# A change to a kernel

A Trainium2 kernel in raw Bass. Each change is traced through the code before it is run; then its result is given, and at the end why.

## The inputs

From the reference program:

~~~python
kernel_name = 'mk_hybrid_d1_jaxref_r8_848a8b'
~~~

The reference program's inputs, by name, type and shape:

~~~text
L0_attn_a_x: float32 [4, 512, 256]
L0_attn_a_Wq: float32 [256, 256]
L0_attn_a_bq: float32 [256]
L0_attn_a_Wk: float32 [64, 256]
L0_attn_a_bk: float32 [64]
L0_attn_a_Wv: float32 [64, 256]
L0_attn_a_bv: float32 [64]
L0_attn_a_Wo: float32 [256, 256]
L0_attn_a_bo: float32 [256]
L0_attn_b_Wq: float32 [256, 256]
L0_attn_b_Wk: float32 [256, 256]
L0_attn_b_Wv: float32 [256, 256]
L0_attn_b_Wo: float32 [256, 256]
L0_attn_b_lambda_q1: float32 [8]
L0_attn_b_lambda_k1: float32 [8]
L0_attn_b_lambda_q2: float32 [8]
L0_attn_b_lambda_k2: float32 [8]
L0_attn_b_subln_weight: float32 [16]
L0_ffn_Wg: float32 [16, 256]
L0_ffn_W1: float32 [16, 176, 256]
L0_ffn_W3: float32 [16, 176, 256]
L0_ffn_W2: float32 [16, 256, 176]
L0_ffn_Ws1: float32 [352, 256]
L0_ffn_Ws3: float32 [352, 256]
L0_ffn_Ws2: float32 [256, 352]
~~~

## The kernel

This version passes the check below. Parts that the changes do not touch are left out, as marked.

~~~python
from contextlib import ExitStack
import math
import numpy as np
import concourse.bass as bass
from concourse import mybir
F32 = mybir.dt.float32
BF16 = mybir.dt.bfloat16
I32 = mybir.dt.int32
ACT = mybir.ActivationFunctionType
ALU = mybir.AluOpType
X = mybir.AxisListType.X
ds = bass.ds
P = 128
B, T, E = 4, 512, 256
TB = T // P
NT = B * TB
CE = E // P
G = 8
# ... lines 19 to 36 left out
RING = 8
SCALE = float(D) ** -0.5
# ... lines 39 to 41 left out
NE, INTER, SHARED = 16, 176, 352
TOPK = 4
TH = NT // 2
NJ = 72
PLAIN = 64
MIXED = NJ - PLAIN
MIX = tuple(range(29, NJ, 6))
MR = 4
MIX_AT = (8, 16, 26, 34) + tuple(j + 12 for j in MIX[:4])
ROUND = 1.5 * 2 ** 23
HALF = P // 2
NP = NJ + MIXED
ROWS = NT * P
# ... lines 55 to 68 stand in the diff
assert EARLY * P <= EARLY_T * P * TOPK - NE * (P - 1)
SCH = [(0, 128), (128, 128), (256, 96)]
# ... lines 71 to 80 left out
def build(nc, ins, out):
    ctx = ExitStack()
    with ctx:
        def sb(name, shape, dt=F32):
            return ctx.enter_context(nc.sbuf_tensor(name, shape, dt))
        def sem(name):
            return ctx.enter_context(nc.semaphore(name))
        x_sb = sb("x_sb", [P, NT, E])
        y_sb = sb("y_sb", [P, NT, EW])
        o_v = 2 * G * NT * 32
        o_p = o_v + G * NT * 34
        o_x = CE * NE * 2 * INTER
        o_s = o_x + NT * E
        o_g = o_s + 2 * CE * SHARED + 3 * E
        o_w = o_g + XR * EW
        arena = sb("arena", [P, max(o_p + RING * 1024, o_w + 1792 + 2 * INTER)])
        px = arena[:, 0:2048].rearrange("p (i t) -> p i t", i=4)
        pswap = arena[:, 2048:4096].rearrange("p (i t) -> p i t", i=4)
        parts = arena[:, 4096:7168].bitcast(BF16).rearrange("p (i a t) -> p i a t", i=4, a=3)
        rot = arena[:, 7168:8192].rearrange("p (a t) -> p a t", a=2)
        v_all = arena[:, o_v:o_p].rearrange("p (g t c) -> p g t c", g=G, t=NT)
        p_ring = arena[:, o_p:o_p + RING * 1024].rearrange("p (r c) -> p r c", r=RING)
        w13 = arena[:, 0:o_x].rearrange("p (c e i) -> p c e i", c=CE, e=NE)
        xnT_all = arena[:, o_x:o_s].rearrange("p (c t) -> p c t", c=CE)
# ... lines 105 to 112 stand in the diff
        hs2 = hs[:, 256:384].rearrange("p (h i) -> p h i", h=2)
        hsT = arena[:, o_w + 1408:o_w + 1792].rearrange("p (c t) -> p c t", c=3)
        gate = arena[:, o_w + 1792:o_w + 1792 + 2 * INTER].rearrange("p (h i) -> p h i", h=2)
        spare = arena[:, o_w:o_w + 2048]
# ... lines 117 to 122 left out
        def part(start, width):
            return scratch[:, start:start + width]
        oT_sb = part(960, T)
# ... lines 126 to 142 left out
        rs = sb("rs", [P, 2, TB * 16])
        xn = sb("xn", [P, TB, E])
# ... lines 145 to 151 stand in the diff
        bv = sb("bv", [P, 64])
        bo = sb("bo", [P, E])
# ... lines 154 to 161 stand in the diff
        sx = part(256, TH * NE).rearrange("p (t e) -> p t e", t=TH)
        slot = part(384, NT * NE).rearrange("p (t e) -> p t e", t=NT)
        s1 = part(640, 3 * TH).rearrange("p (a t) -> p a t", a=3)
        gm = part(664, TH * 4).rearrange("p (t g) -> p t g", t=TH)
        g4 = part(696, 2 * TH * 16).rearrange("p (a t i j) -> p a t i j", a=2, t=TH, i=4)
        g1 = part(952, 3 * TH * 4).rearrange("p (a t g) -> p a t g", a=3, t=TH)
        tot = part(1256, 8 * NE).rearrange("p (a e) -> p a e", a=8)
        own = part(1384, 3 * NE).rearrange("p (a e) -> p a e", a=3)
        own1 = part(1432, 8)
        nt = part(1048, 4 * NE).rearrange("p (a e) -> p a e", a=4)
        slot_f = part(1112, NT * TOPK).rearrange("p (t k) -> p t k", t=NT)
        ord1 = part(1176, 4 * NE).rearrange("p (a e) -> p a e", a=4)
        ordc = part(1240, 8)
        pick = part(1256, NT * TOPK * NE).rearrange("p (t k e) -> p t k e", t=NT, k=TOPK)
        top_i = part(2280, TH * 8).bitcast(mybir.dt.uint32).rearrange("p (t k) -> p t k", t=TH)
        top_f = part(2344, TH * TOPK).rearrange("p (t k) -> p t k", t=TH)
        top = sb("top", [P, NT, 8])
# ... lines 179 to 189 stand in the diff
        place1 = sb("place1", [P, 2, 2 * MIXED], BF16)
        mix = [part(MIX_W * i, MIX_W) for i in range(2)] + [y_flat[:, MIX_W * i:MIX_W * i + MIX_W] for i in range(2)]
        zero = hw[:, 0, 0:EW]
# ... lines 193 to 199 stand in the diff
        o_ps = ctx.enter_context(nc.psum_tensor("o_ps", [P, 512], F32))
        t_ps = ctx.enter_context(nc.psum_tensor("t_ps", [P, 512], F32))
        t_bf = t_ps[:, :].bitcast(BF16)
        ident_f = c_f[:, 0:128]
        o = 128
        low4 = c_f[:, o:o + 16]
        low16 = c_f[:, o + 16:o + 272]
        o += 272
        tiles_i = c_f[:, o:o + NP]
        tiles_1 = c_f[:, o + NP:o + NP + 2 * MIXED]
# ... lines 210 to 218 stand in the diff
        ident_b = c_b[:, 0:128]
        mask_h = c_b[:, 384:640]
        upper = c_b[:, 640:768]
        ones = c_b[:, 768:896]
        def out_ps(t):
            return st_ps[:, t % 2, t // 2 % 2 * 512:t // 2 % 2 * 512 + E]
        def logits_ps(hf):
            return s_ps[:, hf, 256 * hf:256 * hf + TH * NE]
        S = {}
        def sm(name):
            if name not in S:
                S[name] = sem(name)
            return S[name]
# ... lines 232 to 238 left out
        def first_units(s, b, k):
            if s == "a":
                first = (0, 1, 2, 3, 4, 5, 6, 7, 8, 9, 10, 11, 12, 14, 15, 16, 18)
                k += 8 * (b - 2)
                return range(first[k], first[k + 1]) if k >= 0 else range(0)
            spread = (0, 2, 3, 5, 6, 8, 9, 10, 12)
            late = (0, 0, 0, 0, 0, 0, 2, 4, 6)
            if b < 2:
                return range(0) if b == 0 else range(late[k], late[k + 1])
# ... lines 248 to 257 left out
        def mix_w2(i):
            return mix[i][:, 2 * CE * INTER:2 * CE * INTER + E]
        def mix_late(i):
            return mix[i][64:64 + INTER - P, 2 * CE * INTER + E:MIX_W]
# ... lines 262 to 268 stand in the diff
        def past(f, n):
            return n if f == "h" else 0
# ... lines 271 to 274 left out
        def turned(s, kind, t):
            return turns.index((kind, t)) + 1 + ahead(s, len(turns))
        def turn_ps(kind, t):
            return t_ps if turns.index((kind, t)) % 2 == 0 else o_ps
        block = ctx.enter_context(nc.Block())
        x_d = ins["x"].rearrange("b (t p) e -> p (b t) e", p=P)
        out_d = out.rearrange("b (t p) e -> p (b t) e", p=P)
# ... lines 282 to 297 left out
        def sp_stacks(sp, s, m, name):
            b, g = m // G, m % G
            for par in range(2):
# ... lines 301 to 310 left out
                for r, rows in ((0, 24), (24, 16), (40, 8)):
                    sp.dma_start(dst[r:r + rows], k[0:rows]).then_inc(sm(name), 16)
        def sp_store_parts(sp, s, b):
            n = BLOCKS[s]
            for i in range(n):
                sp.wait_ge(sm(s + "_lo"), n * b + i + 1)
                if i % 2 == 0:
                    q = q_d[s][b, i // 2].rearrange("a p t -> p a t")
                    for part, a, m in ((0, 0, 3), (1, 3, 2), (2, 5, 1)):
                        sp.dma_start(q[:, a:a + m], parts[:, i, part].unsqueeze(1).to_broadcast([P, m, T]))\
# ... lines 321 to 323 left out
        def sp_attn(sp, s):
# ... lines 325 to 343 left out
            for n in range(SLOT_N - G):
                if n % 4 == 3:
                    sp_move_maxima(sp, s, (n + 1) // 4)
                sp.wait_ge(sm("t_st_done"), 5 * n + 5 + ahead(s, UNITS * SLOT_N))
                sp_stacks(sp, s, n + G, f"in{n % 2}")
# ... lines 349 to 359 stand in the diff
            n = f + "_w"
            sp.dma_start(ws13[:, 0], ins["ws1"].rearrange("(c p) n -> p c n", p=P)).then_inc(sm(n), 16)
# ... lines 362 to 364 left out
            for c in range(CE):
                sp.dma_start(w13[:, c], ins["w13"][c * P:(c + 1) * P]).then_inc(sm(n + "e"), 16)
                rows = min(P, INTER - c * P)
                sp.dma_start(w2[0:rows, c], ins["w2"][:, c * P:c * P + rows, :].rearrange("e p d -> p e d"))\
                    .then_inc(sm(n + "e"), 16)
        def sp_ffn_slots(sp, f):
            def load(j):
                q = j % XR
                if j not in MIX:
                    sp.dma_start(xg[:, q, :], x_slots[ds(row_of(j), P), :]).then_inc(sm(f"load{q}"), 16)
                    return
                sp.dma_start(xg[0:HALF, q, :], x_slots[ds(row_of(j), HALF), :]).then_inc(sm(f"load{q}"), 16)
                sp.dma_start(xg[HALF:P, q, :], x_slots[ds(row_of(NJ + MIX.index(j)), HALF), :]).then_inc(sm(f"load{q}"), 16)
            def second_weights(m):
                i = m % MR
                if m >= MR:
                    sp.wait_ge(sm("e_y_mm"), MIX[m - MR] + 1 + past(f, NJ))
                e = sp.value_load(tile_e[0:1, NJ + m:NJ + m + 1], min_val=0, max_val=NE - 1)
                for c in range(CE):
                    sp.dma_start(mix_w13(i)[:, c, :], ins["w13"][c * P:(c + 1) * P, ds(e, 1), :].rearrange("p a i -> p (a i)"))\
                        .then_inc(sm(f"mix{i}"), 16)
# ... lines 386 to 405 stand in the diff
                if j == EARLY:
                    for parity in range(2):
                        sp.wait_ge(sm(f"scat{parity}"), 16 * (NT * TOPK // 2) * (1 + past(f, 1)))
                load(j)
                if j in MIX_AT:
                    second_weights(MIX_AT.index(j))
# ... lines 412 to 416 left out
                    sp.dma_start(late2[:, p % WR, :], ins["w2"][ds(e, 1), P:INTER, :].rearrange("a p d -> p (a d)"))\
                        .then_inc(sm(f"wl{p % WR}"), 16)
# ... lines 419 to 429 stand in the diff
            sp.dma_start(c_f[:], ins["c_f"]).then_inc(sm("consts"), 16)
            for i in range(1, B):
                sp.dma_start(x_sb[:, 4 * i:4 * i + 4, :], x_d[:, 4 * i:4 * i + 4, :]).then_inc(sm(f"x_in{i}"), 16)
            sp.dma_start(y_flat[:, 0:896], ins["c_b"]).then_inc(sm("to_cast"), 16)
# ... lines 434 to 442 left out
            sp_ffn_back(sp, "f")
            sp_attn(sp, "b")
# ... lines 445 to 454 stand in the diff
                pool.tensor_tensor(px[:, i], px[:, i], pswap[:, i], ALU.add).then_inc(sm("a_sum"), 1)
            def rest(i):
# ... lines 457 to 497 left out
        def pool_combine(pool, n):
# ... lines 499 to 501 left out
            yv = y_sb[:, b * TB:(b + 1) * TB, 32 * g:32 * g + 32]
            pool.tensor_tensor(yv.rearrange("p t (h c) -> p t h c", h=2), o5[:, :, :, 0, :], o5[:, :, :, 1, :],
                               ALU.add).then_inc(sm("b_comb"), 1)
# ... lines 505 to 516 stand in the diff
                pool.wait_ge(sm("a_xn"), NT)
            pool.tensor_tensor(x_sb[:, t, :], x_sb[:, t, :], bo[:], ALU.add).then_inc(sm("a_bo"), 1)
# ... lines 519 to 541 left out
        def pool_ffn(pool, f):
            def scatter(n):
                t, k = n // TOPK, n % TOPK
                if n >= 2:
# ... lines 546 to 584 stand in the diff
            pool.memset(v_all[:, :, :, D:D + 1], 1.0).then_inc(sm("a_ones"), 1)
# ... lines 586 to 690 left out
        def act_seam(act, s, f):
# ... lines 692 to 694 left out
            def norm(t):
                if t in NORMS:
                    act.wait_ge(sm("e_rstd"), NORMS.index(t) + 1 + past(f, len(NORMS) - 1))
# ... lines 698 to 713 left out
        def act_ffn(act, f):
            for k in range(3 * B):
# ... lines 716 to 718 left out
                act.activation(sil[0:m, k % 2, :], st_ps[0:m, k % 2, 0:512], ACT.Silu).then_inc(sm("e_sil"), 1)
# ... lines 720 to 750 left out
        def dve_stats(dve, section, t):
            n = NT * section + t
            dve.bn_stats(bst[:, n % 2, :], x_sb[:, t, :]).then_inc(sm("st_chain"), 1)
            dve.wait_ge(sm("st_chain"), n + 1)
            dve.bn_aggr(mv[:, t, :], bst[:, n % 2, :]).then_inc(sm("stats"), 1)
# ... lines 756 to 812 left out
        def dve_piece_a(dve, b, k):
# ... lines 814 to 821 left out
            if k == 6 and b == 0:
                dve.wait_ge(sm("to_cast"), 16)
                dve.tensor_copy(c_b[:], y_flat[:, 0:896]).then_inc(sm("cast"), 1)
# ... lines 825 to 836 left out
        def dve_lambda_sums(dve):
# ... lines 838 to 840 left out
            dve.tensor_reduce(lam[:, 0:2], lamv[:].rearrange("p (a c) d -> p a c d", c=2)[:, :, 0, :], X, ALU.add)\
# ... lines 842 to 856 left out
        def dve_prologue(dve, s):
            if s == "a":
# ... lines 859 to 862 left out
                dve.wait_ge(sm("consts"), 16)
# ... lines 864 to 870 stand in the diff
                dve.wait_ge(sm("b_w"), 112)
                dve_lambda_sums(dve)
# ... lines 873 to 879 stand in the diff
                        dve_piece_a(dve, b, k)
# ... lines 881 to 890 left out
        def dve_max(dve, s, m, u, at):
            hp, h0 = m // 4, HG * (m % 4)
            pr0 = h0 // 2
            to = nm[:, hp % 2]
            src = pair_ps[:, at]
            dve.wait_ge(sm("t_s_done"), SPAIRS * m + u + 1 + ahead(s, SPAIRS * SLOT_N))
            if u < 2:
                dst = to[:, 3, :].rearrange("p (par pr) -> p par pr", par=2)[:, :, pr0 + u]
# ... lines 899 to 901 left out
            else:
                dst = to[:, 1, :].rearrange("p (par pr) -> p par pr", par=2)[:, :, pr0:pr0 + 2]
                src = src.rearrange("p a (j k) -> p a j k", j=2)
            dve.tensor_reduce(dst, src, X, ALU.max, negate=not 2 <= u < 4).then_inc(sm("t_max_done"), 1)
        def dve_maxima(dve, s, hp):
            def to(i):
                return nm[:, hp % 2, i, :].rearrange("p (par pr) -> p pr par", par=2)
            dve.wait_ge(sm("t_max_done"), (4 * hp + 4) * SPAIRS + ahead(s, SPAIRS * SLOT_N))
            dve.tensor_reduce(to(2), bm2[:, :, 0:3].rearrange("p (pr par) k -> p pr par k", par=2), X, ALU.max,
                              negate=True)
            dve.tensor_scalar(to(0), bm2[:, :, 3].rearrange("p (pr par) -> p pr par", par=2), -1.0, None, ALU.mult)\
# ... lines 913 to 965 left out
        def dve_prepare(dve, t):
            y = y_sb[:, t, 0:E].rearrange("p (h c) -> p h c", h=16)
            dve.tensor_tensor(y, y, ss[:, t, :].unsqueeze(2).to_broadcast([P, 16, 16]), ALU.mult).then_inc(sm("b_y"), 1)
# ... lines 969 to 975 left out
        def dve_out_x(dve, s, t):
# ... lines 977 to 979 left out
            dve.tensor_tensor(x_sb[:, t, :], x_sb[:, t, :], out_ps(t), ALU.add).then_inc(sm(s + "_out_x"), 1)
            dve.wait_ge(sm(s + "_out_x"), t + 1)
            dve_stats(dve, 1 if s == "a" else 3, t)
        def dve_seam(dve, s):
            if s == "b":
# ... lines 985 to 987 left out
                ch(dve.tensor_scalar(rs[:, 0], last, 1.0 / 16, EPS, ALU.mult, ALU.add))
# ... lines 989 to 1013 stand in the diff
                lg = logits_ps(hf).rearrange("p (t e) -> p t e", t=TH)
                dve.wait_ge(sm("e_lg"), hf + 1 + past(f, 2))
                ch(dve.tensor_reduce(s1[:, 0, :], lg, X, ALU.max))
                dve.tensor_tensor(sx[:], lg, s1[:, 0, :].unsqueeze(2).to_broadcast([P, TH, NE]), ALU.subtract)\
                    .then_inc(sm("e_sx"), 1)
            def scores(hf):
                w = sc[:, hf]
                dve.wait_ge(sm("e_sexp"), hf + 1 + past(f, 2))
                ch(dve.tensor_reduce(s1[:, 1, :], w, X, ALU.add))
                ch(dve.reciprocal(s1[:, 2, :], s1[:, 1, :]))
                ch(dve.tensor_tensor(w, w, s1[:, 2, :].unsqueeze(2).to_broadcast([P, TH, NE]), ALU.mult))
                ch(dve.tensor_reduce(gm[:], w.rearrange("p t (g e) -> p t g e", g=4), X, ALU.max))
                gj = gm[:].unsqueeze(2).to_broadcast([P, TH, 4, 4])
                gi = gm[:].unsqueeze(3).to_broadcast([P, TH, 4, 4])
                l4 = low4.unsqueeze(1).to_broadcast([P, TH, 16])
                f4 = g4[:, 1].rearrange("p t i j -> p t (i j)")
                ch(dve.tensor_tensor(g4[:, 0], gj, gi, ALU.is_gt))
                ch(dve.tensor_tensor(g4[:, 1], gj, gi, ALU.is_equal))
                ch(dve.tensor_tensor(f4, f4, l4, ALU.mult))
                ch(dve.tensor_tensor(g4[:, 0], g4[:, 0], g4[:, 1], ALU.add))
                ch(dve.tensor_reduce(g1[:, 0], g4[:, 0], X, ALU.add))
# ... lines 1035 to 1037 left out
                ch(dve.tensor_tensor(sv, w.rearrange("p t (g e) -> p t g e", g=4),
                                     g1[:, 1].unsqueeze(3).to_broadcast([P, TH, 4, 4]), ALU.mult))
                ch(dve.tensor_tensor(sv, sv, g1[:, 2].unsqueeze(3).to_broadcast([P, TH, 4, 4]), ALU.add))
            def choose(hf):
                n, half = 16 * (hf + past(f, 2)), slice(hf * TH, hf * TH + TH)
                for t in range(TH):
                    dve.max(top[:, hf * TH + t, :], sx[:, t, :]).then_inc(sm("e_top"), 1)
                dve.wait_ge(sm("e_top"), n + TH)
                for t in range(TH):
                    dve.max_index(top_i[:, t, :], top[:, hf * TH + t, :], sx[:, t, :]).then_inc(sm("e_top"), 1)
                dve.wait_ge(sm("e_top"), n + 2 * TH)
                ch(dve.tensor_copy(top_f[:], top_i[:, :, 0:TOPK]))
                sh = [P, TH, TOPK, NE]
                ch(dve.tensor_tensor(pick[:, half], top_f[:].unsqueeze(3).to_broadcast(sh),
                                     experts_i.unsqueeze(1).unsqueeze(1).to_broadcast(sh), ALU.is_equal))
# ... lines 1053 to 1070 left out
            def full_tiles():
                a, r = ord1, ordc
                kpre, single, end, pairs, first, last = (tot[:, i, :] for i in range(6))
# ... lines 1074 to 1095 left out
                ch(dve.tensor_reduce(r[:, 0:2], a[:, 2:4, :], X, ALU.add))
                ch(dve.tensor_scalar(r[:, 2:3], r[:, 0:1], float(NE - 1), -float(NE), ALU.min, ALU.add))
# ... lines 1098 to 1100 left out
            def pair_units():
                ch(dve.tensor_tensor(ord1[:, 2, :], ord1[:, 2, :], tot[:, 3, :], ALU.mult))
                ch(dve.tensor_reduce(own1[:, 6:7], ord1[:, 2, :], X, ALU.add))
                ch(dve.scalar_tensor_tensor(own1[:, 6:7], own1[:, 6:7], -2.0, lane_unit, ALU.mult, ALU.add))
                ch(dve.tensor_scalar(own1[:, 7:8], ordc[:, 0:1], float(NE), 1000.0, ALU.is_ge, ALU.mult))
            def singles():
                o1 = own1
                ch(dve.tensor_scalar(tot[:, 2, :], nt[:, 0, :], -1.0, None, ALU.add))
                ch(dve.tensor_tensor(own[:], tot[:, 0:3, :], ident_f[:, 0:NE].unsqueeze(1).to_broadcast([P, 3, NE]),
                                     ALU.mult))
                ch(dve.tensor_reduce(o1[:, 0:3], own[:], X, ALU.add))
# ... lines 1112 to 1117 left out
                dve.tensor_scalar(place1[:, 0, :], tiles_1, o1[:, 5:6], o1[:, 2:3], ALU.is_equal, ALU.mult)\
                    .then_inc(sm("e_place"), 1)
                dve.tensor_scalar(place1[:, 1, :], tiles_1, o1[:, 5:6], lane_expert, ALU.is_equal, ALU.mult)\
                    .then_inc(sm("e_place"), 1)
            def places():
# ... lines 1123 to 1125 left out
                ch(dve.tensor_scalar(r[:, 5:6], r[:, 4:5], float(EARLY), lane_late, ALU.min, ALU.subtract))
                ch(dve.tensor_scalar(r[:, 6:7], r[:, 4:5], float(EARLY), r[:, 3:4], ALU.is_lt, ALU.mult))
# ... lines 1128 to 1130 left out
                dve.tensor_scalar(place[:, 0, :], tiles_i, r[:, 7:8], own1[:, 6:7], ALU.is_equal, ALU.mult)\
                    .then_inc(sm("e_place"), 1)
# ... lines 1133 to 1140 stand in the diff
                ch(dve.tensor_scalar(tile_e[:], ps[:, NP:2 * NP], float(NE), float(NE - 1), ALU.add, ALU.min))
                ch(dve.tensor_scalar(region, ps[:, NP:2 * NP], float(REGION), float(EMPTY), ALU.mult, ALU.add))
                ch(dve.scalar_tensor_tensor(row, ps[:, 0:NP], float(HALF), region, ALU.mult, ALU.add))
                ch(dve.tensor_scalar(slot_id[:], row[:, 0:NJ], lane_slot[f], None, ALU.add))
                ch(dve.tensor_scalar(slot_id[HALF:P, MIX[0]:NJ:6], row[HALF:P, NJ:NP], lane_slot[f][HALF:P], None, ALU.add))
                ch(dve.tensor_copy(first_row[:, 0:NJ], row[:, 0:NJ]))
                dve.tensor_scalar(first_row[:, NJ:NP], row[:, NJ:NP], float(HALF), None, ALU.add).then_inc(sm("e_order"), 1)
            def add_shared(b):
                dve.wait_ge(sm(f + "_hw_used"), 3 * b + 3 + 2)
                for u in range(TB):
                    t = TB * b + u
                    dve.tensor_tensor(x_sb[:, t, :], x_sb[:, t, :],
                                      (t_ps if u < 2 else o_ps)[:, (u % 2) * E:(u % 2) * E + E], ALU.add)\
                        .then_inc(sm("e_z_free"), 1)
            def weigh(k):
# ... lines 1156 to 1158 left out
                dve.tensor_tensor(hw[0:m, k % 2, :], sil[0:m, k % 2, :], st_ps[0:m, k % 2, 512:1024], ALU.mult)\
# ... lines 1160 to 1185 left out
            dve.wait_ge(sm("e_z_free"), NT + past(f, NT))
# ... lines 1187 to 1195 left out
            def turned(p):
                dve.wait_ge(sm("e_h_tr"), p + 1 + past(f, NJ // 2))
                dve.tensor_copy(hsT[:], st_ps[:, 0, 0:384].rearrange("p (c t) -> p c t", c=3))\
                    .then_inc(sm("e_hT_ev"), 1)
            def result(j):
# ... lines 1201 to 1235 stand in the diff
            inner(1)
            for p in range(NJ // 2):
# ... lines 1238 to 1252 left out
        def _(dve):
# ... lines 1254 to 1256 left out
            dve_ffn(dve, "f")
            dve_prologue(dve, "b")
# ... lines 1259 to 1266 stand in the diff
            if t >= 2:
                pe.wait_ge(sm(s + "_xnT"), t - 1)
# ... lines 1269 to 1551 left out
        def pe_ffn(pe, s, f):
# ... lines 1553 to 1565 left out
            def counts(hf):
# ... lines 1567 to 1571 left out
                for t in range(last):
                    first = max(t + 1, hf * TH)
# ... lines 1574 to 1601 left out
            def shared_out(k):
                b, c, m = k // 3, k % 3, SCH[k % 3][1]
                pe.wait_ge(sm(f + "_sil_free"), k + 3)
                if c == 0 and b > 0:
                    pe.wait_ge(sm("e_z_free"), TB * b + past(f, NT))
# ... lines 1607 to 1623 left out
            def turn_in(p):
                for j in (2 * p, 2 * p + 1):
                    pe.wait_ge(sm(f"load{j % XR}"), loaded(f, j))
# ... lines 1627 to 1633 left out
            def first_layer_mixed(j, e):
                m = MIX.index(j)
                pe.wait_ge(sm(f"mix{m % MR}"), 64 * (m // MR + 1 + past(f, MIXED // MR)))
# ... lines 1637 to 1658 left out
            def second_layer_mixed(p, e0, e1):
# ... lines 1660 to 1671 left out
                pe.matmul(st_ps[HALF:P, 1, 512:512 + E], hsT[64:64 + k2, 2, HALF:P], mix_late(i), start=False, stop=True,
                          tile_position=(64, HALF), skip_group_check=True).then_inc(sm("e_y_mm"), 1)
# ... lines 1674 to 1713 left out
def tile_ranks():
    plain = [j for j in range(NJ) if j not in MIX]
    return np.array([MIX.index(j) + PLAIN if j in MIX else plain.index(j) for j in range(NJ)])
def constants():
    pos = np.arange(T, dtype=np.float32) + np.float32(1)
    theta = (10000.0 ** (-2.0 * np.arange(D // 2) / D)).astype(np.float32)
    ang = (pos[:, None] * theta[None, :]).astype(np.float32)
    cos, sin = np.cos(ang).T, np.sin(ang).T
    rows = np.arange(P) // 16
    rot = np.concatenate([cos[rows % 4], np.where(rows[:, None] < 4, -sin[rows % 4], sin[rows % 4])], 1)
    i4, i16, r = np.arange(4), np.arange(NE), np.arange(P)
    c_f = np.concatenate([
        np.eye(P),
        np.tile((i4[None, :] < i4[:, None]).reshape(1, -1), (P, 1)),
# ... lines 1728 to 1735 stand in the diff
    mh = np.concatenate([np.where((64 * half + r % 64)[:, None] > r[None, :], MASK, 0.0) for half in range(2)], 1)
    c_b = np.concatenate([np.eye(P), ms, ms, mh, r[:, None] < r[None, :], np.ones((P, P))], 1).astype(np.float32)
    return {"c_f": c_f, "c_b": c_b, "rot": rot.astype(np.float32)}
def stack_rows(blk):
    d, par, gg, pr = np.meshgrid(np.arange(D), np.arange(2), np.arange(4), np.arange(PR), indexing="ij")
    return ((4 * (4 * blk + gg) + 2 * pr + par) * D + d).reshape(-1)
def shared_k_rows():
    d, par, g = np.meshgrid(np.arange(D), np.arange(2), np.arange(G), indexing="ij")
    return (g * D + d).reshape(-1)
def kernel(L0_attn_a_x, L0_attn_a_Wq, L0_attn_a_bq, L0_attn_a_Wk, L0_attn_a_bk, L0_attn_a_Wv, L0_attn_a_bv,
# ... lines 1746 to 1750 left out
    n = np.asarray
    arrays = {
        "x": n(L0_attn_a_x),
        "a_wqkv": np.concatenate([n(L0_attn_a_Wq)[stack_rows(0)].T, n(L0_attn_a_Wk)[shared_k_rows()].T,
                                  n(L0_attn_a_Wq)[stack_rows(1)].T, n(L0_attn_a_Wv).T], 1),
        "a_bqk": np.stack([np.roll(bias, 64 * i) for i in range(2) for bias in
# ... lines 1757 to 1760 left out
        "b_wqkv": np.concatenate([w[stack_rows(i)].T for i in range(2) for w in (n(L0_attn_b_Wq), n(L0_attn_b_Wk))]
                                 + [n(L0_attn_b_Wv).T], 1),
        "b_wo": n(L0_attn_b_Wo).T, "b_g": np.tile(n(L0_attn_b_subln_weight), 8)[:, None],
# ... lines 1764 to 1766 left out
        "w13": np.concatenate([n(L0_ffn_W1).transpose(2, 0, 1), n(L0_ffn_W3).transpose(2, 0, 1)], 2),
# ... lines 1768 to 1771 left out
    arrays = {k: np.ascontiguousarray(v) for k, v in arrays.items()}
# ... lines 1773 to 1779 left out
~~~

## The check

Each version is built for the chip and then run in the instruction-level simulator with its race detector on. The run must end, and the outputs must be finite and agree with the reference within bounds. A version can fail by a data race, a semaphore race, a deadlock, NaN or inf, wrong values, a read of memory that it has not written, or a refusal by the build. The simulator fills memory that was never written with NaN and refuses most reads of bytes that still belong to an earlier tile.

## Change 1, to the kernel above

~~~diff
--- before.py
+++ after.py
@@ -55,14 +55,13 @@
 REGION = ROWS
 EMPTY = NE * REGION
 SLOT_ROWS = EMPTY + 4 * P
-EW = E + 2 * TOPK + 1
+EW = E + 3 * TOPK
 MIX_W = 2 * CE * INTER + 2 * E
-ACCS = 3
 XR = 8
+Y_ROWS = ROWS * TOPK + P * XR
 WR = 6
 EARLY_T = 10
 EARLY = 24
-LATE_FIRST = 12
 assert (ROWS * TOPK + NE * (HALF - 1)) // HALF <= 2 * NJ <= 2 * P and NJ % XR == 0 and XR == 2 * B
 assert ROWS * TOPK // P <= PLAIN and NE <= 2 * MIXED and MIXED == len(MIX) <= XR
 assert all(j % 2 == 1 and j >= EARLY for j in MIX)
@@ -105,8 +104,7 @@
         ws13 = arena[:, o_s:o_s + 2 * CE * SHARED].rearrange("p (a c r) -> p a c r", a=2, c=CE)
         ws2 = arena[:, o_g - 3 * E:o_g].rearrange("p (c e) -> p c e", c=3)
         xg = arena[:, o_g:o_w].rearrange("p (q e) -> p q e", q=XR)
-        xm = xg[:, :, E:E + 2 * TOPK].rearrange("p q (a k) -> p q a k", a=2)
-        x_row = xg[:, :, E + 2 * TOPK]
+        xm = xg[:, :, E:EW].rearrange("p q (a k) -> p q a k", a=3)
         xgT = arena[:, o_w:o_w + 1024].rearrange("p (a h c t) -> p a h c t", a=2, h=2, c=CE)
         hs = arena[:, o_w + 1024:o_w + 1408]
         hs1 = hs[:, 0:256].rearrange("p (h i) -> p h i", h=2)
@@ -145,7 +143,7 @@
         xnT2 = sb("xnT2", [P, 2, CE, T])
         xnT = xnT2[:, 0]
         yt = xnT2[:, :, :, :].rearrange("p a c t -> p (a c t)").rearrange("p (q e) -> p q e", q=XR)
-        c_f = sb("c_f", [P, 128 + 16 + 256 + NP + 2 * MIXED + 16 + XR + NT + 6])
+        c_f = sb("c_f", [P, 128 + 16 + 256 + NP + 2 * MIXED + 16 + NT * TOPK + XR + 6])
         c_b = sb("c_b", [P, 128 + 256 + 256 + 256], BF16)
         wqkv = sb("wqkv", [P, CE, 768])
         wo = sb("wo", [P, CE, E])
@@ -154,8 +152,8 @@
         gcol = sb("gcol", [P, 1])
         wg = sb("wg", [P, CE, NE])
         y_flat = y_sb[:, :, :].rearrange("p t e -> p (t e)")
-        back = arena[:, o_p:o_p + NT * E].rearrange("p (t e) -> p t e", t=NT)
-        back2 = arena[:, o_p + NT * E:o_p + 2 * NT * E].rearrange("p (t e) -> p t e", t=NT)
+        back = [part.rearrange("p (u k e) -> p u k e", u=TB, k=TOPK) for part in
+                (arena[:, o_p:o_p + T * 8], arena[:, o_p + T * 8:o_p + T * 16], y_flat[:, 0:T * 8], arena[:, o_p:o_p + T * 8])]
         sil = sb("sil", [P, 2, T])
         hw = sb("hw", [P, 2, T])
         sc = part(0, 2 * TH * NE).rearrange("p (a t e) -> p a t e", a=2, t=TH)
@@ -179,11 +177,11 @@
         taken = sb("taken", [P, NT, NE], BF16)
         slot_i = sb("slot_i", [P, NT, TOPK], I32)
         tile_e = sb("tile_e", [P, NP], I32)
-        dest = sb("dest", [P, NP], I32)
+        dest = sb("dest", [P, NJ], I32)
         where_k = sb("where_k", [P, 4, TOPK])
-        where_n = sb("where_n", [P, 2, 4])
+        where_v = sb("where_v", [P, 4, 2, TOPK])
         slot_id = sb("slot_id", [P, NJ])
-        slot_w = sb("slot_w", [P, NJ])
+        slot_w = sb("slot_w", [P, NJ, 2])
         first_row = sb("first_row", [P, NP], I32)
         full = sb("full", [P, 1], BF16)
         place = sb("place", [P, 2, NP], BF16)
@@ -193,7 +191,7 @@
         x_slots = nc.dram_tensor("x_slots", (SLOT_ROWS, EW), F32).ap()
         q_d = {s: nc.dram_tensor("q_" + s, (B, 2, 6, P, T), BF16).ap() for s in "ab"}
         k_d = {s: nc.dram_tensor("k_" + s, (B, BLOCKS[s] - 2, 3, P, T), BF16).ap() for s in "ab"}
-        y_acc = {f: [nc.dram_tensor(f"y_{f}{a}", (ROWS + 4 * P, E), F32).ap() for a in range(ACCS)] for f in "fh"}
+        y_rows = {f: nc.dram_tensor(f"y_{f}", (Y_ROWS, E), F32).ap() for f in "fh"}
         pair_ps = ctx.enter_context(nc.psum_tensor("pair_ps", [P, RINGP, 2, 512], F32))
         st_ps = pair_ps[:, 0:2].rearrange("p r a c -> p r (a c)")
         s_ps = pair_ps[:, 2]
@@ -210,9 +208,9 @@
         o += NP + 2 * MIXED
         experts_i = c_f[:, o:o + NE]
         o += 16
-        nowhere = c_f[:, o:o + XR]
-        rows_i = c_f[:, o + XR:o + XR + NT]
-        o += XR + NT
+        rows_i = c_f[:, o:o + NT * TOPK].rearrange("p (t k) -> p t k", t=NT)
+        nowhere = c_f[:, o + NT * TOPK:o + NT * TOPK + XR]
+        o += NT * TOPK + XR
         lane, lane_late, lane_unit = c_f[:, o:o + 1], c_f[:, o + 1:o + 2], c_f[:, o + 2:o + 3]
         lane_slot = {"f": c_f[:, o + 3:o + 4], "h": c_f[:, o + 4:o + 5]}
         lane_expert = c_f[:, o + 5:o + 6]
@@ -262,7 +260,7 @@
         def row_loads(q, n):
             return sum(1 + (j in MIX) for j in range(q, n, XR))
         def loads(q):
-            return row_loads(q, NJ) + (2 if q % 2 == 0 else 1)
+            return row_loads(q, NJ) + (1 if q % 2 == 0 else 0)
         def loaded(f, j):
             q = j % XR
             return 16 * (row_loads(q, j + 1) + past(f, loads(q)))
@@ -349,11 +347,6 @@
                 for i in range(n, SLOT_ROWS // (4 * P) if s == "a" else 0, SLOT_N - G):
                     sp.dma_start(x_slots[i * 4 * P:(i + 1) * 4 * P, :].rearrange("(a p) e -> p a e", p=P),
                                  zero.unsqueeze(1).to_broadcast([P, 4, EW])).then_inc(sm("cleared"), 16)
-                if s == "a" and n < 22:
-                    f, a = "fh"[n % 2], 0 if n < 2 else 1 if n < 12 else 2
-                    first = ROWS if n < 2 else (n // 2 - 1) % 5 * 4 * P
-                    sp.dma_start(y_acc[f][a][first:first + 4 * P, :].rearrange("(a p) e -> p a e", p=P),
-                                 zero[:, 0:E].unsqueeze(1).to_broadcast([P, 4, E])).then_inc(sm("cleared"), 16)
             sp_move_maxima(sp, s, 2 * B - 1)
         def sp_ffn_weights(sp, f, attn):
             sp.wait_ge(sm("t_p_free"), UNITS * SLOT_N + ahead(attn, UNITS * SLOT_N))
@@ -386,20 +379,12 @@
                 sp.dma_start(mix_w2(i), ins["w2"][ds(e, 1), 0:P, :].rearrange("a p d -> p (a d)")).then_inc(sm(f"mix{i}"), 16)
                 sp.dma_start(mix_late(i), ins["w2"][ds(e, 1), P:INTER, :].rearrange("a p d -> p (a d)"))\
                     .then_inc(sm(f"mix{i}"), 16)
-            def store_x(b):
-                sp.wait_ge(sm("e_z_free"), TB * (b + 1) + past(f, NT))
-                sp.dma_start(y_acc[f][0][b * T:(b + 1) * T, :].rearrange("(t p) e -> p t e", p=P),
-                             x_sb[:, b * TB:(b + 1) * TB, :]).then_inc(sm("acc_x"), 16)
             def row_of(j):
                 return sp.value_load(first_row[0:1, j:j + 1], min_val=0, max_val=SLOT_ROWS - P)
             sp.wait_ge(sm("e_order"), 1 + past(f, 1))
-            for b in range(B - 1):
-                store_x(b)
             for parity in range(2):
                 sp.wait_ge(sm(f"scat{parity}"), 16 * (EARLY_T * TOPK // 2 + past(f, NT * TOPK // 2)))
             for j in range(NJ):
-                if j == 4:
-                    store_x(B - 1)
                 if j >= XR:
                     sp.wait_ge(sm("e_x_tr"), j - XR + 1 + past(f, NJ))
                     sp.wait_ge(sm("e_dest"), (j - XR) // 4 + 1 + past(f, NJ // 4))
@@ -419,11 +404,16 @@
         def sp_ffn_back(sp, f):
             for q in range(XR):
                 sp.wait_ge(sm(f"store{q}"), 16 * (NJ // XR) * (1 + past(f, 1)))
-            sp.wait_ge(sm("store_second"), 16 * MIXED * (1 + past(f, 1)))
+            rows = y_rows[f][0:ROWS * TOPK, :].rearrange("(t p k) e -> p t k e", p=P, k=TOPK)
             for b in range(B):
-                for a, to in ((0, x_sb), (1, back), (2, back2)):
-                    rows = y_acc[f][a][b * T:(b + 1) * T, :].rearrange("(t p) e -> p t e", p=P)
-                    sp.dma_start(to[:, b * TB:(b + 1) * TB, :], rows).then_inc(sm(f"load{2 * b + a % 2}"), 16)
+                if b == B - 1:
+                    sp.wait_ge(sm(f + "_x"), TB)
+                if f == "f":
+                    sp.dma_start(back[b], rows[:, b * TB:(b + 1) * TB]).then_inc(sm(f"load{2 * b}"), 16)
+                else:
+                    for u in (0, 2):
+                        sp.dma_start(back[b][:, u:u + 2], rows[:, b * TB + u:b * TB + u + 2])\
+                            .then_inc(sm(f"load{2 * b + u // 2}"), 16)
         @block.sync
         def _(sp):
             sp.dma_start(x_sb[:, 0:4, :], x_d[:, 0:4, :]).then_inc(sm("x_in0"), 16)
@@ -445,10 +435,10 @@
             sp_ffn_weights(sp, "h", "b")
             sp_ffn_slots(sp, "h")
             sp_ffn_back(sp, "h")
-            for b in range(B):
-                sp.wait_ge(sm("h_x"), (b + 1) * TB)
-                sp.dma_start(out_d[:, b * TB:(b + 1) * TB, :], x_sb[:, b * TB:(b + 1) * TB, :]).then_inc(sm("stored"), 16)
-            sp.wait_ge(sm("stored"), 16 * B)
+            for t in range(0, NT, 2):
+                sp.wait_ge(sm("h_x"), t + 2)
+                sp.dma_start(out_d[:, t:t + 2, :], x_sb[:, t:t + 2, :]).then_inc(sm("stored"), 16)
+            sp.wait_ge(sm("stored"), 16 * NT // 2)
         def pool_rotated(pool, b):
             def add(i):
                 pool.wait_ge(sm("a_t2"), 3 * b + i + 1)
@@ -505,12 +495,10 @@
             pool.wait_ge(sm("b_comb"), n + 1)
             pool.tensor_tensor(osq[:, n % 2], yv, yv, ALU.mult).then_inc(sm("b_sq"), 1)
         def pool_back(pool):
-            pool.wait_ge(sm("back_sum"), TB)
-            for t in range(TB, NT):
-                if t % TB == 0:
-                    for q in (2 * (t // TB), 2 * (t // TB) + 1):
-                        pool.wait_ge(sm(f"load{q}"), 16 * loads(q))
-                pool.tensor_tensor(back[:, t, :], back[:, t, :], back2[:, t, :], ALU.add).then_inc(sm("back_sum"), 1)
+            for b in range(1, B):
+                pool.wait_ge(sm(f"load{2 * b}"), 16 * loads(2 * b))
+                pool.tensor_tensor(back[b][:, :, 0:2, :], back[b][:, :, 0:2, :], back[b][:, :, 2:4, :], ALU.add)\
+                    .then_inc(sm("back_pool"), 1)
         def pool_out_bias(pool, t):
             if t == 0:
                 pool.wait_ge(sm("a_wo"), 32)
@@ -546,39 +534,20 @@
                     pool.wait_ge(sm(f"scat{n % 2}"), 16 * (n // 2 + past(f, NT * TOPK // 2)))
                 pool.indirect_dma_start(x_slots, bass.IndirectOffsetOnAxis(ap=slot_i[:, t, k:k + 1], axis=0),
                                         y_sb[:, t, :], None).then_inc(sm(f"scat{n % 2}"), 16)
-            outs = [(j, h) for j in range(NJ) for h in range(1 + (j in MIX))]
-            def scatter_out(s):
-                if s >= ACCS:
-                    i, h = outs[s - ACCS]
-                    if h == 0:
-                        pool.wait_ge(sm(f"store{i % XR}"), 16 * (i // XR + 1 + past(f, NJ // XR)))
-                    else:
-                        pool.wait_ge(sm("store_second"), 16 * (MIX.index(i) + 1 + past(f, MIXED)))
-                j, h = outs[s]
-                to = j if h == 0 else NJ + MIX.index(j)
-                pool.indirect_dma_start(y_acc[f][s % ACCS], bass.IndirectOffsetOnAxis(ap=dest[:, to:to + 1], axis=0),
-                                        yt[:, j % XR, :], None, compute_op=ALU.add)\
-                    .then_inc(sm(f"store{j % XR}" if h == 0 else "store_second"), 16)
             def result_out(j):
                 pool.wait_ge(sm("e_dest"), j // 4 + 1 + past(f, NJ // 4))
                 pool.wait_ge(sm("e_y_ev"), j + 1 + past(f, NJ))
-                if j == 0:
-                    pool.wait_ge(sm("acc_x"), 16 * B * (1 + past(f, 1)))
-                scatter_out(outs.index((j, 0)))
-                if j in MIX:
-                    scatter_out(outs.index((j, 1)))
+                pool.indirect_dma_start(y_rows[f], bass.IndirectOffsetOnAxis(ap=dest[:, j:j + 1], axis=0),
+                                        yt[:, j % XR, :], None).then_inc(sm(f"store{j % XR}"), 16)
             pool.wait_ge(sm("e_slots"), 1 + past(f, 2))
-            pool.wait_ge(sm("cleared"), 16 * (SLOT_ROWS // (4 * P) + 22))
+            pool.wait_ge(sm("cleared"), 16 * (SLOT_ROWS // (4 * P)))
             for n in range(TH * TOPK):
                 scatter(n)
             pool.wait_ge(sm("e_slots"), 2 + past(f, 2))
-            for n in range(TH * TOPK, EARLY_T * TOPK + LATE_FIRST):
+            for n in range(TH * TOPK, NT * TOPK):
                 scatter(n)
-            late = range(EARLY_T * TOPK + LATE_FIRST, NT * TOPK)
             for j in range(NJ):
                 result_out(j)
-                for n in late[2 * j:2 * j + 2]:
-                    scatter(n)
         @block.gpsimd
         def _(pool):
             pool.memset(zero, 0.0).then_inc(sm("zeroed"), 1)
@@ -864,7 +833,7 @@
                 dve.wait_ge(sm("a_w"), 64)
             else:
                 for u in range(TB):
-                    dve_back(dve, "f", u)
+                    dve_back(dve, u)
                 dve_rstd(dve, 5, 2, 0, TB)
                 for u in range(TB):
                     dve_ln(dve, s, u)
@@ -873,7 +842,7 @@
             for b in range(B):
                 for k in range(8):
                     if s == "b" and b + 1 < B and k < TB:
-                        dve_back(dve, "f", TB * (b + 1) + k)
+                        dve_back(dve, TB * (b + 1) + k)
                         if k == TB - 1:
                             dve_rstd(dve, 6 + b, 2, TB * (b + 1), TB * (b + 2))
                     if s == "a":
@@ -989,25 +958,41 @@
                 dve_rsqrt(dve, ch, last, rs[:, 0], rs[:, 1])
                 for t in range(READY, NT):
                     dve_prepare(dve, t)
-            dve.tensor_copy(y_sb[:, :, E + 2 * TOPK], rows_i)
+            dve.tensor_copy(y_sb[:, :, E + 2 * TOPK:EW], rows_i)
             for i in range(len(NORMS) - 1):
                 a, c = NORMS[i], NORMS[i + 1]
                 for t in range(a, c):
                     dve_out_x(dve, s, t)
                 dve_seam_rstd(dve, 1 if s == "a" else 3, a, c)
-        def dve_back(dve, f, t):
+        def dve_sum(dve, f, b, u, n):
+            t, part = TB * b + u, back[b][:, u:u + n]
+            done = b * TB + u + n + past(f, NT)
+            dve.tensor_tensor(part[:, :, 0, :], part[:, :, 0, :], part[:, :, 1, :], ALU.add).then_inc(sm("back_sum"), n)
+            dve.wait_ge(sm("back_sum"), done)
+            dve.tensor_tensor(x_sb[:, t:t + n, :], x_sb[:, t:t + n, :], part[:, :, 0, :], ALU.add).then_inc(sm(f + "_x"), n)
+        def dve_back(dve, t):
+            b = t // TB
             if t % TB == 0:
-                for q in (2 * (t // TB), 2 * (t // TB) + 1):
-                    dve.wait_ge(sm(f"load{q}"), 16 * (loads(q) + past(f, loads(q))))
-            if f == "h" or t < TB:
-                dve.tensor_tensor(back[:, t, :], back[:, t, :], back2[:, t, :], ALU.add).then_inc(sm("back_sum"), 1)
-                dve.wait_ge(sm("back_sum"), t + 1 + past(f, NT))
-            else:
-                dve.wait_ge(sm("back_sum"), t + 1)
-            dve.tensor_tensor(x_sb[:, t, :], x_sb[:, t, :], back[:, t, :], ALU.add).then_inc(sm(f + "_x"), 1)
-            if f == "f":
-                dve.wait_ge(sm("f_x"), t + 1)
-                dve_stats(dve, 2, t)
+                if b == 0:
+                    dve.wait_ge(sm("load0"), 16 * loads(0))
+                    dve.tensor_tensor(back[0][:, :, 0:2, :], back[0][:, :, 0:2, :], back[0][:, :, 2:4, :], ALU.add)\
+                        .then_inc(sm("back_half"), 1)
+                    dve.wait_ge(sm("back_half"), 1)
+                else:
+                    dve.wait_ge(sm("back_pool"), b)
+                dve_sum(dve, "f", b, 0, TB)
+                dve.wait_ge(sm("f_x"), TB * (b + 1))
+            dve_stats(dve, 2, t)
+        def dve_last(dve):
+            for b in range(B):
+                for u in (0, 2):
+                    q = 2 * b + u // 2
+                    dve.wait_ge(sm(f"load{q}"), 16 * (loads(q) + row_loads(q, NJ) + 1))
+                    part = back[b][:, u:u + 2]
+                    dve.tensor_tensor(part[:, :, 0:2, :], part[:, :, 0:2, :], part[:, :, 2:4, :], ALU.add)\
+                        .then_inc(sm("back_half"), 1)
+                    dve.wait_ge(sm("back_half"), q + 2)
+                    dve_sum(dve, "h", b, u, 2)
         def dve_ffn(dve, f):
             ch = straight_chain(dve)
             def maxima(hf):
@@ -1133,8 +1118,6 @@
                 dve.tensor_scalar(place[:, 1, :], tiles_i, r[:, 7:8], r[:, 2:3], ALU.is_equal, ALU.mult)\
                     .then_inc(sm("e_place"), 1)
             def order():
-                if f == "f":
-                    ch(dve.tensor_copy(dest[0:HALF, NJ:NP], nowhere[0:HALF]))
                 dve.wait_ge(sm("e_spread"), 1 + past(f, 1))
                 ps = s_ps[:, 1, P:P + 2 * NP]
                 region, row = spare[:, 0:NP], spare[:, NP:2 * NP]
@@ -1201,35 +1184,22 @@
                 dve.wait_ge(sm("e_y_mm"), j + 1 + past(f, NJ))
                 if j >= XR:
                     dve.wait_ge(sm(f"store{j % XR}"), 16 * (j // XR + past(f, NJ // XR)))
-                    if j - XR in MIX:
-                        dve.wait_ge(sm("store_second"), 16 * (MIX.index(j - XR) + 1 + past(f, MIXED)))
-                dve.tensor_scalar(yt[:, j % XR, :], st_ps[:, j % 2, 512:512 + E], slot_w[:, j:j + 1], None, ALU.mult)\
+                dve.tensor_scalar(yt[:, j % XR, :], st_ps[:, j % 2, 512:512 + E], slot_w[:, j, 0:1], None, ALU.mult)\
                     .then_inc(sm("e_y_ev"), 1)
             def where(i, piece):
-                q = 4 * i % XR
-                n = where_n
+                q, four = 4 * i % XR, slice(4 * i, 4 * i + 4)
                 if piece == 0:
                     for j in range(4 * i, 4 * i + 4):
                         dve.wait_ge(sm(f"load{j % XR}"), loaded(f, j))
                     ch(dve.tensor_tensor(where_k[:], xm[:, q:q + 4, 0, :],
-                                         slot_id[:, 4 * i:4 * i + 4].unsqueeze(2).to_broadcast([P, 4, TOPK]), ALU.is_equal))
-                    ch(dve.tensor_tensor(where_k[:], where_k[:], xm[:, q:q + 4, 1, :], ALU.mult))
+                                         slot_id[:, four].unsqueeze(2).to_broadcast([P, 4, TOPK]), ALU.is_equal))
+                    ch(dve.tensor_tensor(where_v[:], xm[:, q:q + 4, 1:3, :],
+                                         where_k[:].unsqueeze(2).to_broadcast([P, 4, 2, TOPK]), ALU.mult))
                 elif piece == 1:
-                    w = slot_w[:, 4 * i:4 * i + 4]
-                    ch(dve.tensor_reduce(w, where_k[:], X, ALU.add))
-                    ch(dve.scalar_tensor_tensor(n[:, 0, :], w, 0.0, nowhere[:, q:q + 4], ALU.is_equal, ALU.mult))
+                    ch(dve.tensor_reduce(slot_w[:, four, :], where_v[:], X, ALU.add))
                 elif piece == 2:
-                    w = slot_w[:, 4 * i:4 * i + 4]
-                    ch(dve.scalar_tensor_tensor(n[:, 1, :], w, 0.0, x_row[:, q:q + 4], ALU.is_gt, ALU.mult))
-                    two = [j for j in MIX if 4 * i <= j < 4 * i + 4]
-                    for j in two:
-                        m, k = NJ + MIX.index(j), j - 4 * i
-                        ch(dve.tensor_tensor(dest[HALF:P, m:m + 1], n[HALF:P, 0, k:k + 1], n[HALF:P, 1, k:k + 1], ALU.add))
-                    put = dve.tensor_tensor(dest[:, 4 * i:4 * i + 4], n[:, 0, :], n[:, 1, :], ALU.add)
-                    for j in two:
-                        ch(put)
-                        put = dve.tensor_copy(dest[HALF:P, j:j + 1], nowhere[HALF:P, 0:1])
-                    put.then_inc(sm("e_dest"), 1)
+                    dve.scalar_tensor_tensor(dest[:, four], slot_w[:, four, 1], float(Y_ROWS), nowhere[:, q:q + 4], ALU.add, ALU.min)\
+                        .then_inc(sm("e_dest"), 1)
             for piece in range(3):
                 where(0, piece)
             inner(0)
@@ -1259,8 +1229,7 @@
             dve_attn(dve, "b")
             dve_seam(dve, "b")
             dve_ffn(dve, "h")
-            for t in range(NT):
-                dve_back(dve, "h", t)
+            dve_last(dve)
         def pe_turn(pe, s, b, u):
             t = TB * b + u
             pe.wait_ge(sm(s + "_xn"), t + 1)
@@ -1728,8 +1697,8 @@
         np.tile((i16[None, :] < i16[:, None]).reshape(1, -1), (P, 1)),
         np.tile(np.concatenate([tile_ranks(), np.arange(PLAIN, NJ), np.arange(MIXED) - 5000 - MIXED + 1,
                                 np.arange(MIXED) - 4000 - MIXED + 1, i16])[None, :], (P, 1)),
-        ROWS + P * (np.arange(XR)[None, :] // ACCS) + r[:, None],
-        P * np.arange(NT)[None, :] + r[:, None],
+        (TOPK * (P * np.arange(NT)[None, :, None] + r[:, None, None]) + np.arange(TOPK) - Y_ROWS).reshape(P, -1),
+        TOPK * ROWS + P * np.arange(XR)[None, :] + r[:, None],
         r[:, None] * np.array([1, 1, 2, 1, 1, 1])[None, :]
         + np.array([0, EARLY, 0, 1, 1 + SLOT_ROWS, -NE])[None, :]], 1).astype(np.float32)
     ms = np.where(r[None, :] > r[:, None], MASK, 0.0)
~~~

### Trace

1. Hunks in order.
 - Constants: `EW` 265 to 268, `Y_ROWS` = 8192 + 1024 = 9216, `ACCS` and `LATE_FIRST` removed.
 - `xm` now has three groups of four columns; `x_row` is gone.
 - `c_f` gains 48 columns; `back` becomes four views; `dest` is [P,72]; `where_v` is new; `slot_w` is [P,72,2].
 - DRAM: `y_acc` is replaced by `y_rows`. `loads(q)` changes.
 - SP: accumulator clears, `store_x` and the `store_second` wait go. `sp_ffn_back` and the output stores change.
 - Pool: `pool_back` works per batch, all scatters come first, and there is one plain scatter per tile.
 - DVE: `dve_sum`, `dve_back`, `dve_last`, `where`, `result`.
 - Host: `rows_i` comes before `nowhere`.

2. Do the constant columns agree? Host order after the tile block is 64 row values, 8 nowhere values, 6 lanes. The device reads `rows_i` at o..o+64, `nowhere` at o+64..o+72, then `o += NT * TOPK + XR`. The width has 64 + 8 + 6. The host expression has shape (128,16,4), reshaped to 64 columns, matching "(t k)". They agree.

3. Arena sizes. o_p = 12544, o_g = 17536, o_w = 17536 + 8·268 = 19680, end 21824. `back[0]` is 12544..16640 and `back[1]` 16640..20736, the bytes of the old `back` and `back2`. `back[2]` is `y_flat[:, 0:4096]` of 16·268 = 4288 columns. Each view is 4·4·256 = 4096. The comprehension variable `part` does not leak over the function `part`. SBUF growth is under 1 KiB per partition (192 + 96 + 192 + 128 + 288 − 64 bytes = 832); the total cannot be formed.

4. Does `dest` come out right? `where_k` is 1 at the matching k. `where_v` = [weight, row − 9216] times that, shapes [P,4,2,4] on both sides. The reduce gives `slot_w[:, four, :]` as [P,4,2].
 - Match, t=0, p=5, k=2: 22 − 9216 + 9216 = 22, min with at least 8192 gives 22.
 - Last: 4·2047 + 3 = 8191, still below 8192.
 - No match: 0 + 9216, min with 8192 + 128q + r (at most 9215) gives the dump row.
 All are integers below 2^24, hence exact in fp32. A cleared row has id 0 while `lane_slot` starts at 1. A stale "f" row in "h" misses because of the `SLOT_ROWS` offset.

5. Mixed tiles, j=29: `order` sets `slot_id[HALF:P, MIX[0]:NJ:6]` from the second half's first row, and `load` fills the upper half from there. One 128-row scatter therefore carries both halves, with distinct destinations. The dropped second scatter loses nothing, and `dest` columns NJ..NP have no remaining printed reader.

6. Can unordered scatters collide? Real rows are unique per (token, k). Dump rows of j and j+8 coincide. For j=8, `result(8)` waits `store0` ≥ 16 before writing `yt`, and Pool waits `e_y_ev` ≥ 9; so scatter 8 follows the landed scatter 0. For j=71, the wait is `store7` ≥ 128. In "h", past adds 9·16. Without accumulation no read-modify-write needs order, which is what the Trainium skill's DMA page warns about for accumulating DMAs. The same chain keeps two DMAs from sharing one `store` semaphore in flight, and up to eight use different ones.

7. Metadata in `y_sb`: `tensor_copy(y_sb[:, :, E + 2 * TOPK:EW], rows_i)` is [P,16,4] to [P,16,4] and runs in each seam, in "b" after `mix` or `back[2]` overwrote the area. It precedes DVE's later `e_slots` increments in the same FIFO, with chained waits between. The writers of ids and weights are in left-out lines, with unchanged columns.

8. Removed waits. `cleared` becomes 16·(33280/512) = 16·65 and SP issues just those 65. `acc_x` guarded the accumulator, now unused. The extra 22 clears have no consumer left. The clear source is `hw[:, 0, 0:268]`, inside 512, and the memset covers `zero` whole.

9. Pool now issues all 64 scatters before `result_out(0)`. Could it deadlock? They need `e_slots` 2, `cleared` and their own parity completions only. DVE blocks on `store` first at j=8, after Pool can reach those tiles. SP at j=24 waits for all scatters, now earlier. No cycle appears. Early loads beside late scatters existed before; the `EARLY` placement separates their rows. `mix[2]` in `y_flat` loads at j=26, after the all-scatter wait.

10. Read-back. `(t p k) e` gives row 512t + 4p + k, the `dest` formula, and all 8192 rows are written. SP waits each `store{q}` ≥ 144 (288 in "h"). That implies all `e_y_ev`, thus all PE work on `mix`, `xg` and `hs` is done; `back[2]` over `y_flat` is safe from the FFN's readers.

11. Load counts. In "f" `load{2b}` gets one extra, matching `loads`. In "h", q = 2b + u/2 covers 0..7 with one each, and `dve_last` waits loads(q) + row_loads + 1. For q=5: row_loads twice, plus 1. In "f", DVE takes `load0`, Pool takes `load2`, `load4`, `load6`, and DVE waits `back_pool` b. "h" row loads start after `e_order`, behind all of these.

12. `back[3]` reuses `back[0]`. SP waits `sm(f + "_x") ≥ 4`. In "f", `dve_sum(…, 0, 0, TB)` adds 4 on the x add, the last reader of `back[0]`. In "h", two adds of 2 reach 4, again after the last reader. DVE's batch 0 waits only `load0`, so no cycle with Pool's `load6`.

13. Chains in `dve_sum`: the half-add is waited through `back_half` (1; then q+2 = 2..9) or `back_pool`. `back_sum` targets are 4, 8, 12, 16, then 18..32, equal to running totals. `f_x` is waited before `dve_stats`. Are increments of 4 and 2 on a compute instruction legal? The Trainium skill's quick reference says compute semaphores step by 1, though it gives no build refusal; this is a residual risk.

14. Does `x_sb` still hold x plus shared output? `add_shared` writes it, and DVE waits `e_z_free` ≥ NT. No printed FFN line uses `x_sb` as scratch after that. In prologue "b", `back[3]` is consumed at b=2, k=0, no later than old t=15. `y_sb` is next written by `pool_combine`, in Pool's order and behind attention results that need DVE's prologue; the call lines are left out.

15. Output: eight stores, each after `h_x` ≥ t+2, and a final wait of 128 = 8·16. Engine rules: Pool's operands are SBUF only; `scalar_tensor_tensor` with a strided fp32 input and int32 output has ordinary form.

16. No step ended in a fault. The riskiest new access is the DMA into `back[3]` over `back[0]`, closed by `sp.wait_ge(sm(f + "_x"), TB)`. Next are the unordered plain scatters, closed by unique rows and the `store{j % XR}` wait. What remains is the multi-step increments, the SBUF total and left-out users of `x_sb` or `y_sb`. The forecast is a pass.

Verdict before the run: it passes the check (chance of passing: 81 in 100).

### Result

The version passed the check. It also gave the right result on a Trainium2 chip.

## Why change 1 passed

A near version failed with a semaphore race:

~~~text
SemaphoreRace: Pool (I-6212) increments semaphore 179:back_half from 1 to 2 and is not ordered after DVE (I-11315)'s wait for it >= 1, which can be met by DVE (I-11314) (incremented it to 1) and also by this update: on hardware the wait may pass after either.
~~~

From that version to this one:

~~~diff
--- before.py
+++ after.py
@@ -499,5 +499,5 @@
                 pool.wait_ge(sm(f"load{2 * b}"), 16 * loads(2 * b))
                 pool.tensor_tensor(back[b][:, :, 0:2, :], back[b][:, :, 0:2, :], back[b][:, :, 2:4, :], ALU.add)\
-                    .then_inc(sm("back_half"), 1)
+                    .then_inc(sm("back_pool"), 1)
         def pool_out_bias(pool, t):
             if t == 0:
@@ -980,5 +980,5 @@
                     dve.wait_ge(sm("back_half"), 1)
                 else:
-                    dve.wait_ge(sm("back_half"), b + 1)
+                    dve.wait_ge(sm("back_pool"), b)
                 dve_sum(dve, "f", b, 0, TB)
                 dve.wait_ge(sm("f_x"), TB * (b + 1))
@@ -992,5 +992,5 @@
                     dve.tensor_tensor(part[:, :, 0:2, :], part[:, :, 0:2, :], part[:, :, 2:4, :], ALU.add)\
                         .then_inc(sm("back_half"), 1)
-                    dve.wait_ge(sm("back_half"), B + q + 1)
+                    dve.wait_ge(sm("back_half"), q + 2)
                     dve_sum(dve, "h", b, u, 2)
         def dve_ffn(dve, f):
~~~

The riskiest place is the first read-back batch, where two engines do the same kind of half-add. DVE adds the halves of `back[0]`, increments `back_half` and waits for 1 before `dve_sum` reads the result. Pool adds the halves of `back[1]` after only `pool.wait_ge(sm(f"load{2 * b}"), 16 * loads(2 * b))`. Nothing orders that add after DVE's wait.

In the near version Pool incremented `back_half` too. The message names Pool (I-6212) taking it from 1 to 2, unordered after DVE (I-11315)'s wait for >= 1, which DVE (I-11314) or this update can meet. If Pool came first, DVE could pass before its own add had landed and sum stale bytes (harm on a chip likely, not run). The Trainium skill's VectorE page says the DRAIN does not make a same-engine read-after-write safe.

Here `.then_inc(sm("back_pool"), 1)` gives Pool its own counter, awaited by `dve.wait_ge(sm("back_pool"), b)` for 1, 2 and 3. `back_half` is incremented only by DVE: 1 in "f", then `q + 2`, 2 to 9, in "h". The deciding rule comes from the message: an increment that can also meet a wait must be ordered after that wait or after the increments that the wait counted.

The trace in hindsight. The forecast was right. Steps 11 and 13 decided the part that the near version tests: step 11 gives `load0` to DVE and the other loads to Pool, and step 13 counts `back_half` and `back_pool` separately. Neither asks whether one engine's increment could meet the other's wait, so the separation was used without being named as the protection. The result settles the doubts kept open in steps 13 and 16: the increments of 4 and 2 build and run, on the chip too, and the SBUF total fits. Steps 7 and 14 rested partly on left-out lines, for the writers of ids and weights and for the `pool_combine` calls.

To carry over. When a sum is split between two engines, check for each wait on a shared semaphore whether the other engine's increment can meet it first; if nothing orders that increment after the wait or after the increments that the wait counted, totals that add up do not suffice.
